# A change to a kernel

A Trainium2 kernel in raw Bass for eight cores. Each change is traced through the code before it is run; then its result is given, and at the end why.

## The reference

~~~python
import numpy as np
import jax
import jax.numpy as jnp
def _softmax(x, axis=-1):
    return jax.nn.softmax(x, axis=axis)
def _gelu(x):
    return jax.nn.gelu(x, approximate=True)
def _silu(x):
    return jax.nn.silu(x)
def _sigmoid(x):
    return jax.nn.sigmoid(x)
def _layernorm(x, axis=-1, eps=1e-5):
    m = jnp.mean(x, axis=axis, keepdims=True)
    v = jnp.var(x, axis=axis, keepdims=True)
    return (x - m) / jnp.sqrt(v + eps)
def _scatter_add(tgt, idx, src, axis=0):
    return tgt.at[idx].add(src)
def _segment_sum(src, seg, n):
    return jax.ops.segment_sum(src, seg, n)
kernel_name = 'mk_conv_seq_d1_conv_nchw192_8aa788'
def setup_inputs(seed: int = 0):
    np.random.seed(seed)
    _w = jnp.asarray
    def _rec_inputs():
        import jax
        import jax.numpy as jnp
        _gk = jax.random.key(seed)
        x = -0.0001538 + 1 * jax.random.normal(jax.random.fold_in(_gk, 1), (8, 192, 64, 64), jnp.float32)
        return x
    x = _rec_inputs()
    def _L0_conv_setup():
        import jax, jax.numpy as jnp
        import numpy as np
        LATENT = 96
        RDK = LATENT ** 0.5
        key = jax.random.key(seed)
        k1, k2, k3, k4, k5 = jax.random.split(key, 5)
        B, C, H, W = (8, 192, 64, 64)
        x = jax.random.normal(k1, (B, C, H, W), dtype=jnp.float32)
        Wt = jax.random.normal(k2, (3 * LATENT, C), dtype=jnp.float32) * 0.05
        bt = jax.random.normal(k3, (3 * LATENT,), dtype=jnp.float32) * 0.05
        Wd = jax.random.normal(k4, (C, LATENT), dtype=jnp.float32) * 0.05
        bd = jax.random.normal(k5, (C,), dtype=jnp.float32) * 0.05
        return {'x': x, 'Wt': Wt, 'bt': bt, 'Wd': Wd, 'bd': bd}
    _L0_conv_all = _L0_conv_setup()
    _L0_conv_in = {k: v for k, v in _L0_conv_all.items() if k in ('Wt', 'bt', 'Wd', 'bd', )}
    del _L0_conv_all
    return {
        "x": x,
        "L0_conv_Wt": _L0_conv_in["Wt"],
        "L0_conv_bt": _L0_conv_in["bt"],
        "L0_conv_Wd": _L0_conv_in["Wd"],
        "L0_conv_bd": _L0_conv_in["bd"],
    }
def reference(x, L0_conv_Wt, L0_conv_bt, L0_conv_Wd, L0_conv_bd):
    import jax
    import jax.numpy as jnp
    def _L0_conv_ref(x, Wt, bt, Wd, bd):
        import jax, jax.numpy as jnp
        import numpy as np
        LATENT = 96
        RDK = LATENT ** 0.5
        B, C, H, W = x.shape
        N = H * W
        t = jnp.einsum('bchw,oc->bohw', x, Wt) + bt[None, :, None, None]
        Q = t[:, :LATENT]
        V = t[:, LATENT:2 * LATENT]
        K = t[:, 2 * LATENT:]
        Qf = Q.reshape(B, LATENT, N)
        Vf = V.reshape(B, LATENT, N)
        Kf = K.reshape(B, LATENT, N)
        score = jnp.einsum('bcq,bck->bqk', Qf, Kf) / jnp.asarray(RDK, x.dtype)
        index = jax.nn.softmax(score, axis=1)
        out = jnp.einsum('bcq,bqk->bck', Vf, index).reshape(B, LATENT, H, W)
        out = jnp.einsum('bchw,oc->bohw', out, Wd) + bd[None, :, None, None]
        return out + x
    def _gn(v, G=32, eps=1e-5):
        B_, C_, H_, W_ = v.shape
        g = v.reshape(B_, G, C_ // G, H_, W_)
        m = jnp.mean(g, axis=(2, 3, 4), keepdims=True)
        s = jnp.var(g, axis=(2, 3, 4), keepdims=True)
        return ((g - m) / jnp.sqrt(s + eps)).reshape(v.shape)
    def _ln_c(v, eps=1e-6):
        m = jnp.mean(v, axis=1, keepdims=True)
        s = jnp.var(v, axis=1, keepdims=True)
        return (v - m) / jnp.sqrt(s + eps)
    def _ln_t(v, eps=1e-5):
        m = jnp.mean(v, axis=-1, keepdims=True)
        s = jnp.var(v, axis=-1, keepdims=True)
        return (v - m) / jnp.sqrt(s + eps)
    def _to_tokens(v):
        B_, C_, H_, W_ = v.shape
        return v.reshape(B_, C_, H_ * W_).transpose(0, 2, 1)
    def _from_tokens(t, like):
        B_, C_, H_, W_ = like.shape
        return t.transpose(0, 2, 1).reshape(B_, C_, H_, W_)
    x = _L0_conv_ref(x, L0_conv_Wt, L0_conv_bt, L0_conv_Wd, L0_conv_bd)
    return x
_drawn_inputs = setup_inputs
def setup_inputs(seed=0):
    import zlib
    import numpy as np
    out = dict(_drawn_inputs(seed))
    spreads = {}
    factors = {'L0_conv_Wt': 4.226}
    for name, (base, spread) in spreads.items():
        noise = np.random.default_rng([zlib.crc32(name.encode()), seed]).standard_normal(out[name].shape)
        drawn = base * np.exp(spread * noise) if base else spread * noise
        out[name] = jnp.asarray(drawn.astype(out[name].dtype))
    for name, factor in factors.items():
        out[name] = (out[name] * factor).astype(out[name].dtype)
    return out
~~~

## The kernel

This version passes the check below. Parts that the changes do not touch are left out, as marked.

~~~python
from contextlib import ExitStack
import numpy as np
import concourse.bass as bass
import concourse.mybir as mybir
from concourse.bass_utils import run_bass_kernel_spmd
F32 = mybir.dt.float32
F32R = mybir.dt.float32r
F16 = mybir.dt.float16
I32 = mybir.dt.int32
ALU = mybir.AluOpType
ACT = mybir.ActivationFunctionType
AX = mybir.AxisListType
P = 128
CHUNK = 512
def attention_conv_kernel(nc, x, x_parts, w_parts, wd, identity, out):
    C, N = x.shape
    L = wd.shape[0] - 1
    W3 = 3 * L
    R = C - P
    BIAS_LO = R + 32
    RB = BIAS_LO + 1
    HALVES = 2
    CH = C // HALVES
    CHUNKS = N // CHUNK
    QT = N // P
    KT = CHUNK // P
    MAXES = KT * CHUNKS
    V2 = 2 * L + 1
    ACC_STRIDE = CHUNK // 2
    HALF = CHUNK // 2
    END_ORDER = (1, 0)
    SCALE = float(L) ** -0.5
    P_SCALE_LOG = 10
    P_SHIFT = P_SCALE_LOG * float(np.log(2.0))
    QK_TOP_LOG = 11
    V_TOP_LOG = 14
    ROW_LOG = 15
    LS = L + 2
    LEAST = 2.0 ** -40
    EXPONENT_BITS = 0x7F800000
    KINDS = "qvk"
    S_RING = 3
    M_RING = 2
    P_RING = 5
    LAG = 2
    FIRST_QB = 2
    PASSES = [(0, 0, KT * FIRST_QB), (0, KT * FIRST_QB, QT)] + [(c, 0, QT) for c in range(1, CHUNKS)]
    LAST_PASS = len(PASSES) - 1
    BASE = [sum(end - first for _, first, end in PASSES[:p]) for p in range(len(PASSES) + 1)]
    TILES = BASE[-1]
    MAX_BASE = [b for b in BASE]
    PASS_OF = [p for p, (_, first, end) in enumerate(PASSES) for _ in range(first, end)]
    QK = [(name[0], int(name[1:])) for name in "k0 q0 q1 q2 q3 q4 q5 q6 q7 k1 k2 k3 k4 k5 k6 k7".split()]
    FROM_PSUM = 3
    TILE_BANK = {"k0": "s0", "q0": "s1", "q1": "s2", "q2": "a0", "q3": "a1", "q4": "a0", "q5": "a1", "q6": "a0",
                 "q7": "a1"}
    Y_USES = [(name[0], int(name[1:])) for name in "v0 v1 k1 k2 k3 k4 v2 v3 f0 v4 v5 v6 v7 k5 k6 k7".split()]
    Y_AT = {(0, 0): ("k", 2), (0, 2): ("k", 3), (0, 4): ("k", 4), (0, 6): ("v", 2),
            (1, 1): ("v", 3), (1, 5): ("v", 4), (1, 9): ("v", 5), (1, 13): ("v", 6), (1, 17): ("v", 7),
            (1, 21): ("k", 5), (2, 5): ("k", 6), (2, 10): ("k", 7)}
    WD_AT = (1, 19)
    FACTOR_AT = (1, 3)
    EARLY_MAXES = 4
    MAX_AT = []
    for p in range(LAST_PASS):
        pairs = (BASE[p + 1] - BASE[p]) // 2
        first, end = (0, pairs - 1) if p == 0 else (1, pairs - 2)
        start = EARLY_MAXES if p == 0 else 0
        due = BASE[p + 2] - BASE[p + 1] - start
        MAX_AT.append({2 * (first + i): range(start + i * due // (end - first), start + (i + 1) * due // (end - first))
                       for i in range(end - first)})
    JOIN_AT = [2 * (BASE[1] - BASE[0]) // 2 - 1] + [BASE[p + 1] - BASE[p] - 4 for p in range(1, LAST_PASS)]
    def maxima_at(p, r):
        due = MAX_AT[p].get(r - r % 2, ()) if p < LAST_PASS else ()
        return due[r % 2:r % 2 + 1], due[2:] if r % 2 else ()
    POOL_LO = list(range(BASE[1]))
    POOL_BEHIND = {("k", 2): [0], ("k", 3): [1, 2], ("k", 4): [3, 4], ("v", 2): [5, 6]}
    TURN_AT = [QT - 8] * LAST_PASS + [6]
    PROJECT_AT = [[QT - 5, QT - 1]] * LAST_PASS + [[10, 13]]
    y_view = out.rearrange("(h c) n -> c h n", h=HALVES)
    x_view = x.rearrange("(h c) n -> c h n", h=HALVES)
    ctx = ExitStack()
    with ctx:
        def sb(name, shape, dt=F32):
            return ctx.enter_context(nc.sbuf_tensor(name, shape, dt))
        def bank(name):
            return ctx.enter_context(nc.psum_tensor(name, [P, CHUNK], F32))
        def sem(name):
            return ctx.enter_context(nc.semaphore(name))
        x_stage = sb("x_stage", [P, CHUNKS, 2, CHUNK])
        x_hi = sb("x_hi", [P, CHUNKS, 2, CHUNK], F32R)
        x_lo = sb("x_lo", [P, CHUNKS, 2, CHUNK], F32R)
        w_in = sb("w_in", [P, 3, W3])
        wd_in = sb("wd_in", [L + 1, C])
        wa_hi = sb("wa_hi", [P, W3], F32R)
        wa_lo = sb("wa_lo", [P, W3], F32R)
        wb_mix = sb("wb_mix", [P, W3], F32R)
        wb_bias = sb("wb_bias", [RB, W3], F32R)
        wd_hi = sb("wd_hi", [L + 1, C], F32R)
        wd_lo = sb("wd_lo", [L + 1, C], F32R)
        ident = sb("ident", [P, P])
        ones = sb("ones", [P, P])
        x_part_max = sb("x_part_max", [P, CHUNKS])
        w_max = sb("w_max", [P, 3])
        b_max = sb("b_max", [P, 3])
        warm = sb("warm", [P, 1])
        stats = sb("stats", [P, P])
        stat_max = sb("stat_max", [P, 1])
        stat_diag = sb("stat_diag", [P, 7])
        stat_all = sb("stat_all", [P, 7])
        bound = sb("bound", [P, 3])
        inverse_bound = sb("inverse_bound", [P, 3])
        to_half = sb("to_half", [P, 3])
        v_power = sb("v_power", [P, 1])
        s_scale = sb("s_scale", [P, 1])
        q_hi = sb("q_hi", [LS, N], F16)
        q_lo = sb("q_lo", [L, N], F16)
        k_hi = sb("k_hi", [LS, N + CHUNK], F16)
        k_lo = sb("k_lo", [L, N], F16)
        v_all = sb("v_all", [L, N])
        v_ops = sb("v_ops", [P, QT, V2 + 1], F16)
        v_copied = sb("v_copied", [P, KT, L])
        copied = sb("copied", [L, 3, CHUNK])
        part_max = sb("part_max", [P, KT, CHUNKS])
        neg_max = sb("neg_max", [P, KT])
        max_rows = sb("max_rows", [P, 2, KT], F16)
        minus_row = sb("minus_row", [LS, 1], F16)
        first_factor = sb("first_factor", [P, KT])
        acc_first = sb("acc_first", [P, KT, V2])
        p_hi = sb("p_hi", [P, P_RING, CHUNK], F16)
        p_lo = sb("p_lo", [P, P_RING, CHUNK], F16)
        p_full = sb("p_full", [P, 2, CHUNK])
        acc_sb = sb("acc_sb", [P, KT, V2])
        inverse = sb("inverse", [P, KT])
        att = sb("att", [P, KT, L + 1])
        att_hi = sb("att_hi", [L + 1, CHUNK], F32R)
        att_lo = sb("att_lo", [L + 1, CHUNK], F32R)
        y_sb = sb("y_sb", [CH, HALVES, CHUNK])
        wa_in, wb_in, bias_in = (w_in[:, i, :] for i in range(3))
        s_bank = [bank(f"s_bank{i}") for i in range(S_RING)]
        acc_bank = [bank(f"acc_bank{i}") for i in range(2)]
        y_bank = bank("y_bank")
        m_bank = [bank(f"m_bank{i}") for i in range(M_RING)]
        by_name = {"s0": s_bank[0], "s1": s_bank[1], "s2": s_bank[2], "a0": acc_bank[0], "a1": acc_bank[1]}
        end_s_bank = m_bank
        end_turn_bank = [y_bank, m_bank[0]]
        end_y_bank = [s_bank[0:2], [s_bank[2], m_bank[1]]]
        wa_landed = sem("wa_landed")
        wb_landed = sem("wb_landed")
        bias_landed = sem("bias_landed")
        wd_landed = sem("wd_landed")
        ident_in = sem("ident_in")
        bias_rows = sem("bias_rows")
        x_ones_set = sem("x_ones_set")
        columns_set = sem("columns_set")
        w_hi_done = sem("w_hi_done")
        w_lo_done = sem("w_lo_done")
        x_in = [[sem(f"x_in{part}_{j}") for j in range(CHUNKS)] for part in range(2)]
        x_hi_done = sem("x_hi_done")
        xa_lo_done = sem("xa_lo_done")
        xb_lo_done = sem("xb_lo_done")
        x_max_done = sem("x_max_done")
        bound_part = sem("bound_part")
        stat_done = sem("stat_done")
        stat_turned = sem("stat_turned")
        stat_spread = sem("stat_spread")
        scale_step = sem("scale_step")
        v_made = sem("v_made")
        v_out = sem("v_out")
        tile_made = sem("tile_made")
        tile_hi_done = sem("tile_hi_done")
        tile_lo_done = sem("tile_lo_done")
        tile_copied = sem("tile_copied")
        copy_lo_done = sem("copy_lo_done")
        v_turned = sem("v_turned")
        v_hi_done = sem("v_hi_done")
        v_copy_done = sem("v_copy_done")
        v_lo_done = sem("v_lo_done")
        wd_scaled = sem("wd_scaled")
        wd_hi_done = sem("wd_hi_done")
        wd_done = sem("wd_done")
        max_made = sem("max_made")
        max_taken = sem("max_taken")
        max_joined = sem("max_joined")
        max_rows_done = sem("max_rows_done")
        max_row_in = sem("max_row_in")
        keys_again = sem("keys_again")
        factor_made = sem("factor_made")
        factor_done = sem("factor_done")
        first_joined = sem("first_joined")
# ... lines 191 to 220 left out
        HALVES_KNOWN = 7
        S_SCALE_KNOWN = 8
        V_POWER_KNOWN = 9
        def half_cols(a):
            return slice(a * HALF, (a + 1) * HALF)
        def end_sums(s, c0, c1):
            return acc_bank[s // 2][:, (s % 2) * ACC_STRIDE + c0:(s % 2) * ACC_STRIDE + c1]
        def cols(j):
            return slice(j * CHUNK, (j + 1) * CHUNK)
        def pass_cols(p):
            return cols(p)
        def max_cols(p):
            return cols(0 if p <= 1 else p)
        def tile_bank(kind, i):
            name = f"{kind}{i}"
            return by_name[TILE_BANK[name]] if name in TILE_BANK else y_bank
        def wait_qk(eng, kind, i):
            u = QK.index((kind, i))
            if u < FROM_PSUM:
                eng.wait_ge(tile_lo_done, u + 1)
            else:
                eng.wait_ge(copy_lo_done, u - FROM_PSUM + 1)
        def wait_s_free(eng, g):
            if g in POOL_LO:
                eng.wait_ge(p_done, g + 1)
            else:
                eng.wait_ge(p_lo_done, g + 1 - sum(h <= g for h in POOL_LO))
        def wait_p_lo(eng, g):
            if g in POOL_LO:
                eng.wait_ge(pool_lo_done, POOL_LO.index(g) + 1)
            else:
                eng.wait_ge(p_lo_done, g + 1 - sum(h <= g for h in POOL_LO))
        def wait_y_free(eng, kind, i):
            at = Y_USES.index((kind, i))
            if at == 0:
                eng.wait_ge(scale_step, 3)
            elif Y_USES[at - 1][0] == "v":
                eng.wait_ge(v_copy_done, Y_USES[at - 1][1] + 1)
            elif Y_USES[at - 1][0] == "f":
                eng.wait_ge(factor_done, 1)
            else:
                eng.wait_ge(tile_copied, QK.index(Y_USES[at - 1]) - FROM_PSUM + 1)
        block = ctx.enter_context(nc.Block())
        @block.sync
        def _(sp):
            def load_x(j):
                for part in range(2):
                    sp.dma_start(x_stage[:, j, part, :], x_parts[:, part, cols(j)]).then_inc(x_in[part][j], 16)
            def move_max_rows(p):
                sp.wait_ge(max_rows_done, 2 * p + 2)
                for r in range(2):
                    row = k_hi[L + r:L + r + 1, pass_cols(p)].rearrange("o (p t) -> o p t", t=KT)
                    sp.dma_start(row, max_rows[:, r, :]).then_inc(max_row_in, 16)
            def load_x_res(c):
                if c >= 1:
                    sp.wait_ge(y_out, 16 * HALVES * c)
                sp.dma_start(y_sb[:, :, :], x_view[:, :, cols(c)]).then_inc(x_res_in, 16)
            def store_y(c):
                for h in range(HALVES):
                    sp.wait_ge(y_done, HALVES * c + h + 1)
                    sp.dma_start(y_view[:, h, cols(c)], y_sb[:, h, :]).then_inc(y_out, 16)
# ... lines 282 to 323 left out
            def copy_lo(u):
                kind, i = QK[u]
                n = u - FROM_PSUM
                hi, lo = (q_hi, q_lo) if kind == "q" else (k_hi, k_lo)
                at = max_cols(i + 1) if kind == "k" else cols(i)
                pool.wait_ge(tile_copied, n + 1)
                nc.gpsimd.tensor_tensor(lo[:, cols(i)], copied[:, n % 3, :], hi[0:L, at], ALU.subtract)\
                    .then_inc(copy_lo_done, 1)
            def copied_v_lo(i):
                tiles = slice(i * KT, (i + 1) * KT)
                pool.wait_ge(v_copy_done, i + 1)
                nc.gpsimd.tensor_tensor(v_ops[:, tiles, L + 1:V2], v_copied[:, :, :], v_ops[:, tiles, 0:L],
                                        ALU.subtract).then_inc(v_lo_done, 1)
# ... lines 337 to 342 left out
            def pool_lo(g):
                n = POOL_LO.index(g)
                pool.wait_ge(p_done, g + 1)
                nc.gpsimd.tensor_tensor(p_lo[:, g % P_RING, :], p_full[:, n % 2, :], p_hi[:, g % P_RING, :],
                                        ALU.subtract).then_inc(pool_lo_done, 1)
# ... lines 348 to 399 left out
        def _(pe):
            def max_product(p, n):
                number = MAX_BASE[p] + n
                kt, qb = n % KT, PASSES[p][1] // KT + n // KT
                if p <= 1 and kt == 0:
                    pe.wait_ge(tile_hi_done, QK.index(("q", qb)) + 1)
                if p >= 2 and n == 0:
                    pe.wait_ge(tile_hi_done, QK.index(("k", p - 1)) + 1)
                if number < M_RING:
                    pe.wait_ge(v_out, CHUNKS - M_RING + number + 1)
                else:
                    pe.wait_ge(max_taken, number - M_RING + 1)
                k = k_hi[0:L, max_cols(p)].rearrange("l (p t) -> l t p", t=KT)
                nc.tensor.matmul(m_bank[number % M_RING][:, :], k[:, kt, :], q_hi[0:L, cols(qb)],
                                 start=True, stop=True).then_inc(max_made, 1)
            def make_tile(kind, i):
                s = slice(KINDS.index(kind) * L, (KINDS.index(kind) + 1) * L)
                first = (kind, i) == ("v", 0)
                if kind == "v":
                    o = m_bank[i % M_RING][0:L, :]
                    if i >= M_RING:
                        pe.wait_ge(v_out, i - M_RING + 1)
                else:
                    o = tile_bank(kind, i)[0:L, :]
                    if kind == "k" and i >= 1:
                        wait_y_free(pe, kind, i)
                    elif kind == "q" and i >= 4:
                        pe.wait_ge(tile_copied, QK.index(("q", i - 2)) - FROM_PSUM + 1)
                if first:
                    pe.wait_ge(w_hi_done, 1)
                pe.wait_ge(x_hi_done, 2 * i + 1)
                nc.tensor.matmul(o, wa_hi[:, s], x_hi[:, i, 0, :], start=True, stop=False)
                if first:
                    pe.wait_ge(w_lo_done, 1)
                nc.tensor.matmul(o, wa_lo[:, s], x_hi[:, i, 0, :], start=False, stop=False)
                if first:
                    pe.wait_ge(w_lo_done, 2)
                pe.wait_ge(x_hi_done, 2 * i + 2)
                nc.tensor.matmul(o, wb_mix[:, s], x_hi[:, i, 1, :], start=False, stop=False)
                if first:
                    pe.wait_ge(w_lo_done, 3)
                    pe.wait_ge(x_ones_set, 1)
                pe.wait_ge(xb_lo_done, i + 1)
                nc.tensor.matmul(o, wb_bias[:, s], x_lo[0:RB, i, 1, :], start=False, stop=False)
                pe.wait_ge(xa_lo_done, i + 1)
                nc.tensor.matmul(o, wa_hi[:, s], x_lo[:, i, 0, :], start=False, stop=True)\
                    .then_inc(v_made if kind == "v" else tile_made, 1)
            def turn_stats():
                pe.wait_ge(ident_in, 16)
                pe.wait_ge(columns_set, 2)
                pe.wait_ge(stat_done, 5)
                nc.tensor.transpose(y_bank[:, 0:P], stats[:, :], ident[:, :]).then_inc(stat_turned, 1)
            def spread_stats():
                pe.wait_ge(scale_step, 2)
                nc.tensor.matmul(y_bank[:, P:P + 7], ones[:, :], stat_diag[:, :], start=True, stop=True)\
                    .then_inc(stat_spread, 1)
            def turn_v(i):
                pe.wait_ge(v_out, i + 1)
                wait_y_free(pe, "v", i)
                for t in range(KT):
                    q = slice(i * CHUNK + t * P, i * CHUNK + (t + 1) * P)
                    last = nc.tensor.transpose(y_bank[:, t * L:(t + 1) * L], v_all[:, q], ident[0:L, 0:L])
                last.then_inc(v_turned, 1)
            def first_drop():
                wait_y_free(pe, "f", 0)
                for s in range(KT):
                    for p, sign in ((1, q_hi[L:LS, 0:1]), (0, minus_row[L:LS, :])):
                        keys = slice(pass_cols(p).start + s * P, pass_cols(p).start + (s + 1) * P)
                        last = nc.tensor.matmul(y_bank[:, s:s + 1], k_hi[L:LS, keys], sign, start=p == 1, stop=p == 0)
                last.then_inc(factor_made, 1)
            def lo_scores(g):
                p = PASS_OF[g]
                c, first, _ = PASSES[p]
                t = first + g - BASE[p]
                if g >= S_RING:
                    wait_s_free(pe, g - S_RING)
                else:
                    pe.wait_ge(tile_lo_done, g + 1)
                if g == BASE[p]:
                    wait_qk(pe, "k", c)
                    if p == 1:
# ... lines 481 to 487 left out
            def hi_scores(g):
                p = PASS_OF[g]
                t = PASSES[p][1] + g - BASE[p]
                if g == 0:
                    pe.wait_ge(columns_set, 5)
                if g == BASE[p]:
                    pe.wait_ge(max_row_in, 32 * (p + 1))
                q = slice(t * P, (t + 1) * P)
                dst = s_bank[g % S_RING][:, :]
                nc.tensor.matmul(dst, q_hi[:, q], k_hi[:, pass_cols(p)], start=False, stop=True).then_inc(s_made, 1)
            def last_scores():
                pe.wait_ge(max_taken, MAXES * CHUNKS)
                c = CHUNKS - 1
                q = slice((QT - 1) * P, QT * P)
                k_at = pass_cols(LAST_PASS)
                for a in END_ORDER:
                    dst = end_s_bank[a][:, 0:HALF]
                    lo = slice(c * CHUNK + a * HALF, c * CHUNK + (a + 1) * HALF)
                    hi = slice(k_at.start + a * HALF, k_at.start + (a + 1) * HALF)
                    nc.tensor.matmul(dst, q_hi[0:L, q], k_lo[:, lo], start=True, stop=False)
                    nc.tensor.matmul(dst, q_lo[:, q], k_hi[0:L, hi], start=False, stop=False)
                    nc.tensor.matmul(dst, q_hi[:, q], k_hi[:, hi], start=False, stop=True).then_inc(end_s_made, 1)
            def key_sums(g, s):
                p = PASS_OF[g]
                t = PASSES[p][1] + g - BASE[p]
                starts, stops = g == BASE[p], g == BASE[p + 1] - 1
                k = slice(s * P, (s + 1) * P)
                a = (s % 2) * ACC_STRIDE
                hi = (p_hi, V2)
                lo = (p_lo, L + 1)
                for part, (parts, width) in enumerate((hi, lo) if starts else (lo, hi)):
                    last = nc.tensor.matmul(acc_bank[s // 2][:, a:a + width], parts[:, g % P_RING, k],
                                            v_ops[:, t, 0:width], start=(starts and s % 2 == 0 and part == 0),
                                            stop=(stops and s % 2 == 1 and part == 1), skip_group_check=True)
                return last
            def add_pv(g):
                p = PASS_OF[g]
                t = PASSES[p][1] + g - BASE[p]
                if p <= 1 and t % KT == 0:
                    pe.wait_ge(v_lo_done, t // KT + 1)
                if g == 0:
                    pe.wait_ge(tile_copied, QK.index(("q", 7)) - FROM_PSUM + 1)
                if g == BASE[p] and p >= 1:
                    for half in range(2):
                        pe.wait_ge(acc_out[half], p)
                wait_p_lo(pe, g)
                for s in range(KT):
                    last = key_sums(g, s)
                last.then_inc(pv_done, 1)
            def add_last_pv():
                for n, a in enumerate(END_ORDER):
                    pe.wait_ge(end_p_lo_done, n + 1)
                    for s in range(2 * a, 2 * a + 2):
                        last = key_sums(TILES - 1, s)
                    last.then_inc(end_pv_done, 1)
            def turn_att(c):
                pe.wait_ge(att_done, c + 1)
                if c == 0:
                    pe.wait_ge(tile_copied, len(QK) - FROM_PSUM)
                else:
                    pe.wait_ge(y_done, HALVES * c)
                for s in range(KT):
                    last = nc.tensor.transpose(y_bank[0:L + 1, s * P:(s + 1) * P], att[:, s, :], ident[:, :])
                last.then_inc(att_turned, 1)
            def project(c, h):
                if h == 0:
                    pe.wait_ge(att_lo_done, c + 1)
                    if c == 0:
                        pe.wait_ge(wd_done, 1)
                else:
                    pe.wait_ge(y_done, HALVES * c + h)
                s = slice(h * CH, (h + 1) * CH)
                o = y_bank[0:CH, :]
                nc.tensor.matmul(o, wd_hi[:, s], att_hi[:, :], start=True, stop=False)
                nc.tensor.matmul(o, wd_lo[:, s], att_hi[:, :], start=False, stop=False)
                nc.tensor.matmul(o, wd_hi[:, s], att_lo[:, :], start=False, stop=True).then_inc(y_made, 1)
            make_tile("v", 0)
            make_tile("k", 0)
            make_tile("v", 1)
            make_tile("q", 0)
            make_tile("v", 2)
            make_tile("v", 3)
            make_tile("q", 1)
            make_tile("v", 4)
            make_tile("v", 5)
            make_tile("q", 2)
            make_tile("v", 6)
            turn_stats()
            make_tile("q", 3)
            spread_stats()
            make_tile("v", 7)
            max_product(0, 0)
            max_product(0, 1)
            turn_v(0)
            max_product(0, 2)
            make_tile("q", 4)
            max_product(0, 3)
            max_product(0, 4)
            make_tile("q", 5)
            max_product(0, 5)
            max_product(0, 6)
            turn_v(1)
            max_product(0, 7)
            make_tile("q", 6)
            max_product(1, 0)
            max_product(1, 1)
            make_tile("q", 7)
            max_product(1, 2)
            make_tile("k", 1)
            max_product(1, 3)
            for g0 in range(0, TILES, 2):
                p = PASS_OF[g0]
                scored = [g0, g0 + 1]
                if g0 >= TILES - 4:
                    scored = [*scored, TILES - 1, TILES - 2] if g0 == TILES - 4 else []
                for g in scored:
                    r = g - BASE[p]
                    if g == TILES - 1:
                        last_scores()
                        continue
                    lo_scores(g)
                    hi_scores(g)
                    for n in maxima_at(p, r)[0]:
                        max_product(p + 1, n)
                    if (p, r) in Y_AT:
                        kind, i = Y_AT[p, r]
                        if kind == "v":
                            turn_v(i)
                        else:
                            make_tile(kind, i)
                    if (p, r) == FACTOR_AT:
                        first_drop()
                    if p >= 2:
                        if r == TURN_AT[p]:
                            turn_att(p - 2)
                        if r in PROJECT_AT[p]:
                            project(p - 2, PROJECT_AT[p].index(r))
                for g in (g0, g0 + 1):
                    if g >= LAG:
                        add_pv(g - LAG)
                    for n in maxima_at(p, g - BASE[p])[1]:
                        max_product(p + 1, n)
            for g in range(TILES - LAG, TILES - 1):
                add_pv(g)
            add_last_pv()
            for n, a in enumerate(END_ORDER):
                for s in range(2 * a, 2 * a + 2):
                    pe.wait_ge(end_joined, 2 * n + s % 2 + 1)
                    last = nc.tensor.transpose(end_turn_bank[a][0:L + 1, (s % 2) * P:(s % 2 + 1) * P], att[:, s, :],
                                               ident[:, :])
                last.then_inc(end_turned, 1)
            for n, a in enumerate(END_ORDER):
                parts = [(end_y_bank[a][h][0:CH, 0:HALF], slice(h * CH, (h + 1) * CH)) for h in range(HALVES)]
                groups = [parts] if n == 0 else [parts[0:1], parts[1:2]]
                for group in groups:
                    pe.wait_ge(end_hi_done, n + 1)
                    for o, s in group:
                        nc.tensor.matmul(o, wd_hi[:, s], att_hi[:, half_cols(a)], start=True, stop=False)
                        nc.tensor.matmul(o, wd_lo[:, s], att_hi[:, half_cols(a)], start=False, stop=False)
                    pe.wait_ge(end_lo_done, n + 1)
                    for o, s in group:
                        nc.tensor.matmul(o, wd_hi[:, s], att_lo[:, half_cols(a)], start=False, stop=True)\
                            .then_inc(end_made, 1)
        @block.scalar
        def _(act):
            exp_scale = nc.scalar.alloc_register("exp_scale")
            def split_x(j, part):
                act.wait_ge(x_in[part][j], 16)
                nc.scalar.activation(x_hi[:, j, part, :], x_stage[:, j, part, :], ACT.Copy).then_inc(x_hi_done, 1)
            def v_to_sbuf(i):
                act.wait_ge(v_made, i + 1)
                nc.scalar.activation(v_all[:, cols(i)], m_bank[i % M_RING][0:L, :], ACT.Copy).then_inc(v_out, 1)
            def tile_hi(kind, i):
                u = QK.index((kind, i))
                act.wait_ge(tile_made, u + 1)
                kind_at = KINDS.index(kind)
                src = tile_bank(kind, i)[0:L, :]
                dst = q_hi[0:L, cols(i)] if kind == "q" else k_hi[0:L, max_cols(i + 1)]
                scale = to_half[0:L, kind_at:kind_at + 1]
                nc.scalar.activation(dst, src, ACT.Copy, scale=scale).then_inc(tile_hi_done, 1)
                if u >= FROM_PSUM:
                    n = u - FROM_PSUM
                    if n >= 3:
                        act.wait_ge(copy_lo_done, n - 2)
                    nc.scalar.activation(copied[:, n % 3, :], src, ACT.Copy, scale=scale).then_inc(tile_copied, 1)
            def turned_v_hi(i):
                act.wait_ge(v_turned, i + 1)
                src = y_bank[:, 0:KT * L].rearrange("p (t l) -> p t l", t=KT)
                scale = to_half[:, 1:2]
                nc.scalar.activation(v_ops[:, i * KT:(i + 1) * KT, 0:L], src, ACT.Copy, scale=scale)\
                    .then_inc(v_hi_done, 1)
                if i >= 1:
                    act.wait_ge(v_lo_done, i)
                nc.scalar.activation(v_copied[:, :, :], src, ACT.Copy, scale=scale).then_inc(v_copy_done, 1)
            def acc_to_sbuf(p):
                act.wait_ge(pv_done, BASE[p + 1])
                if p >= 2:
                    act.wait_ge(att_done, p - 1)
                dst = acc_sb if p >= 1 else acc_first
                nc.scalar.activation(dst[:, 0:2, :],
                                     acc_bank[0][:, :].rearrange("p (s v) -> p s v", s=2)[:, :, 0:V2], ACT.Copy)\
                    .then_inc(acc_out[0], 1)
            def turned_att_hi(c):
                act.wait_ge(att_turned, c + 1)
                if c >= 1:
                    act.wait_ge(y_made, HALVES * c)
                nc.scalar.activation(att_hi[:, :], y_bank[0:L + 1, :], ACT.Copy).then_inc(att_hi_done, 1)
            def exponentials(g):
                act.wait_ge(s_made, g + 1)
                if g >= P_RING:
                    act.wait_ge(pv_done, g - P_RING + 1)
                s = s_bank[g % S_RING][:, :]
                nc.scalar.activation(p_hi[:, g % P_RING, :], s, ACT.Exp, bias=P_SHIFT, scale=exp_scale)
                if g in POOL_LO:
                    n = POOL_LO.index(g)
                    if n >= 2:
                        act.wait_ge(pool_lo_done, n - 1)
                    full = p_full[:, n % 2, :]
                else:
                    full = s
                nc.scalar.activation(full, s, ACT.Exp, bias=P_SHIFT, scale=exp_scale).then_inc(p_done, 1)
            def last_exponentials():
                g = TILES - 1
                act.wait_ge(pv_done, g - P_RING + 1)
                for n, a in enumerate(END_ORDER):
                    act.wait_ge(end_s_made, n + 1)
                    s = end_s_bank[a][:, 0:HALF]
                    nc.scalar.activation(p_hi[:, g % P_RING, half_cols(a)], s, ACT.Exp, bias=P_SHIFT, scale=exp_scale)
                    nc.scalar.activation(s, s, ACT.Exp, bias=P_SHIFT, scale=exp_scale).then_inc(end_p_done, 1)
            nc.scalar.dma_start(w_in[:, 1, :], w_parts[:, 1, :]).then_inc(wb_landed, 16)
            nc.scalar.dma_start(w_in[R:RB, 2, :], w_parts[R:RB, 2, :]).then_inc(bias_landed, 16)
            act.wait_ge(columns_set, 1)
            nc.scalar.activation(warm[:, :], ones[:, 0:1], ACT.Exp)
            act.wait_ge(wa_landed, 16)
            nc.scalar.activation(wa_hi[:, :], wa_in, ACT.Copy).then_inc(w_hi_done, 1)
            act.wait_ge(wb_landed, 16)
            nc.scalar.activation(wb_mix[:, :], wb_in, ACT.Copy).then_inc(w_hi_done, 1)
            for part in range(2):
                split_x(0, part)
            for j in range(1, CHUNKS):
                for part in range(2):
                    split_x(j, part)
                if j >= 2:
                    v_to_sbuf(j - 2)
            for i in range(CHUNKS - 2, CHUNKS):
                v_to_sbuf(i)
            act.wait_ge(scale_step, HALVES_KNOWN)
            tile_hi("k", 0)
            tile_hi("q", 0)
            tile_hi("q", 1)
            tile_hi("q", 2)
            turned_v_hi(0)
            for i in range(3, 6):
                tile_hi("q", i)
            turned_v_hi(1)
            tile_hi("q", 6)
# ... lines 744 to 747 left out
            for g in range(TILES):
                p = PASS_OF[g]
                r = g - BASE[p]
                if g == TILES - 1:
                    last_exponentials()
# ... lines 753 to 782 left out
        def _(dve):
            def take_max(p, n):
                number = MAX_BASE[p] + n
                kt, qb = n % KT, PASSES[p][1] // KT + n // KT
                dve.wait_ge(max_made, number + 1)
                nc.vector.tensor_reduce(part_max[:, kt, qb:qb + 1], m_bank[number % M_RING][:, :], axis=AX.X,
                                        op=ALU.max).then_inc(max_taken, 1)
            def join_max(p):
                dve.wait_ge(max_taken, MAX_BASE[p + 1])
                nc.vector.tensor_reduce(neg_max[:, :], part_max[:, :, 0:PASSES[p][2] // KT], axis=AX.X, op=ALU.max,
                                        negate=True).then_inc(max_joined, 1)
            def split_max(p):
                dve.wait_ge(max_joined, p + 1)
                if p >= 1:
                    dve.wait_ge(max_row_in, 32 * p)
                nc.vector.tensor_scalar(max_rows[:, 0, :], neg_max[:, :], 2.0 ** -ROW_LOG, None, ALU.mult)\
                    .then_inc(max_rows_done, 1)
                dve.wait_ge(max_rows_done, 2 * p + 1)
                nc.vector.scalar_tensor_tensor(max_rows[:, 1, :], neg_max[:, :], 2.0 ** -ROW_LOG,
                                               max_rows[:, 0, :], ALU.mult, ALU.subtract).then_inc(max_rows_done, 1)
            def x_maximum(j):
                for part in range(2):
                    dve.wait_ge(x_in[part][j], 16)
                nc.vector.tensor_reduce(x_part_max[:, j:j + 1], x_stage[:, j, :, :], axis=AX.XY, op=ALU.max,
                                        apply_absolute_value=True).then_inc(x_max_done, 1)
# ... lines 808 to 821 left out
                    last = nc.vector.tensor_scalar(stats[R:RB, 4 + at:5 + at], b_max[R:RB, at:at + 1], LEAST, less,
                                                   ALU.max, ALU.mult)
                    last.then_inc(stat_done, 1)
            def xb_lo(j):
                dve.wait_ge(x_hi_done, 2 * j + 2)
                nc.vector.tensor_tensor(x_lo[0:R, j, 1, :], x_stage[0:R, j, 1, :], x_hi[0:R, j, 1, :], ALU.subtract)\
                    .then_inc(xb_lo_done, 1)
            def x_all_maximum():
                dve.wait_ge(bound_part, 5)
                dve.wait_ge(x_max_done, CHUNKS)
                nc.vector.tensor_reduce(stats[:, 0:1], x_part_max[:, :], axis=AX.X, op=ALU.max).then_inc(stat_done, 2)
            def find_scales():
                dve.wait_ge(stat_turned, 1)
                nc.vector.tensor_reduce(stat_max[:, :], y_bank[:, 0:P], axis=AX.X, op=ALU.max).then_inc(scale_step, 1)
                dve.wait_ge(scale_step, 1)
                nc.vector.tensor_scalar(stat_diag[:, :], ident[:, 0:7], stat_max[:, 0:1], None, ALU.mult)\
                    .then_inc(scale_step, 1)
                dve.wait_ge(stat_spread, 1)
                nc.vector.tensor_copy(stat_all[:, :], y_bank[:, P:P + 7]).then_inc(scale_step, 1)
                dve.wait_ge(scale_step, 3)
                nc.vector.scalar_tensor_tensor(bound[:, :], stat_all[:, 1:4], stat_all[:, 0:1], stat_all[:, 4:7],
                                               ALU.mult, ALU.add).then_inc(scale_step, 1)
                dve.wait_ge(scale_step, 4)
                nc.vector.tensor_scalar(bound[:, :].bitcast(I32), bound[:, :].bitcast(I32), EXPONENT_BITS, None,
                                        ALU.bitwise_and).then_inc(scale_step, 1)
                dve.wait_ge(scale_step, 5)
                nc.vector.reciprocal(inverse_bound[:, :], bound[:, :]).then_inc(scale_step, 1)
                dve.wait_ge(scale_step, 6)
                nc.vector.tensor_scalar(to_half[:, :], inverse_bound[:, :], 2.0 ** QK_TOP_LOG, None, ALU.mult)\
                    .then_inc(scale_step, 1)
                nc.vector.scalar_tensor_tensor(s_scale[:, :], bound[:, 0:1], SCALE * 2.0 ** (-2 * QK_TOP_LOG),
                                               bound[:, 2:3], ALU.mult, ALU.mult).then_inc(scale_step, 1)
                nc.vector.tensor_scalar(v_power[:, :], bound[:, 1:2], 2.0 ** -QK_TOP_LOG, None, ALU.mult)\
                    .then_inc(scale_step, 1)
            def held_lo(kind, i):
                u = QK.index((kind, i))
                hi, lo = (q_hi, q_lo) if kind == "q" else (k_hi, k_lo)
                kind_at = KINDS.index(kind)
                dve.wait_ge(tile_hi_done, u + 1)
                nc.vector.scalar_tensor_tensor(lo[:, cols(i)], tile_bank(kind, i)[0:L, :],
                                               to_half[0:L, kind_at:kind_at + 1], hi[0:L, cols(i)], ALU.mult,
                                               ALU.subtract).then_inc(tile_lo_done, 1)
            def acc_to_sbuf(p):
                dve.wait_ge(pv_done, BASE[p + 1])
                if p >= 2:
                    dve.wait_ge(att_done, p - 1)
                dst = acc_sb if p >= 1 else acc_first
                nc.vector.tensor_copy(dst[:, 2:4, :],
                                      acc_bank[1][:, :].rearrange("p (s v) -> p s v", s=2)[:, :, 0:V2])\
                    .then_inc(acc_out[1], 1)
            def invert(c):
                if c == 0:
                    dve.wait_ge(first_added, 1)
                else:
                    for half in range(2):
                        dve.wait_ge(acc_out[half], c + 2)
                nc.vector.reciprocal(inverse[:, :], acc_sb[:, :, L]).then_inc(inverse_done, 1)
            def turned_att_lo(c):
                dve.wait_ge(att_hi_done, c + 1)
                nc.vector.tensor_tensor(att_lo[:, :], y_bank[0:L + 1, :], att_hi[:, :], ALU.subtract)\
                    .then_inc(att_lo_done, 1)
            def add_x(c, h):
                if h == 0:
                    dve.wait_ge(x_res_in, 16 * (c + 1))
                dve.wait_ge(y_made, HALVES * c + h + 1)
                nc.vector.tensor_tensor(y_sb[:, h, :], y_bank[0:CH, :], y_sb[:, h, :], ALU.add).then_inc(y_done, 1)
            def lo_exponentials(g):
                dve.wait_ge(p_done, g + 1)
                nc.vector.tensor_tensor(p_lo[:, g % P_RING, :], s_bank[g % S_RING][:, :], p_hi[:, g % P_RING, :],
                                        ALU.subtract).then_inc(p_lo_done, 1)
            def last_lo_exponentials():
                g = TILES - 1
                for n, a in enumerate(END_ORDER):
                    dve.wait_ge(end_p_done, n + 1)
                    nc.vector.tensor_tensor(p_lo[:, g % P_RING, half_cols(a)], end_s_bank[a][:, 0:HALF],
                                            p_hi[:, g % P_RING, half_cols(a)], ALU.subtract).then_inc(end_p_lo_done, 1)
            nc.vector.memset(wb_bias[R:BIAS_LO, :].bitcast(F32), 0.0).then_inc(bias_rows, 1)
            dve.wait_ge(w_hi_done, 1)
            nc.vector.tensor_tensor(wa_lo[:, :], wa_in, wa_hi[:, :], ALU.subtract).then_inc(w_lo_done, 1)
            dve.wait_ge(wb_landed, 16)
            dve.wait_ge(bias_rows, 1)
            nc.vector.tensor_copy(wb_bias[0:R, :], wb_in[0:R, :]).then_inc(bias_rows, 1)
            dve.wait_ge(bias_landed, 16)
            for row in (R, BIAS_LO):
                nc.vector.tensor_copy(wb_bias[row:row + 1, :], bias_in[row:row + 1, :]).then_inc(bias_rows, 1)
            dve.wait_ge(w_hi_done, 2)
            nc.vector.tensor_tensor(wb_mix[R:P, :], wb_in[R:P, :], wb_mix[R:P, :], ALU.subtract).then_inc(w_lo_done, 1)
            dve.wait_ge(bias_rows, 4)
            nc.vector.tensor_tensor(wb_bias[BIAS_LO:RB, :], bias_in[BIAS_LO:RB, :], wb_bias[BIAS_LO:RB, :],
                                    ALU.subtract).then_inc(w_lo_done, 1)
            for j in range(CHUNKS - 1):
                if j == 0:
                    dve.wait_ge(x_ones_set, 1)
                xb_lo(j)
                x_maximum(j)
                if j == 1:
                    weight_bounds()
            x_maximum(CHUNKS - 1)
            x_all_maximum()
            xb_lo(CHUNKS - 1)
            find_scales()
            held_lo("k", 0)
            take_max(0, 0)
            take_max(0, 1)
            held_lo("q", 0)
            for n in range(2, KT * FIRST_QB):
                take_max(0, n)
            join_max(0)
            split_max(0)
            held_lo("q", 1)
            for n in range(EARLY_MAXES):
                take_max(1, n)
            for g in range(TILES):
                p = PASS_OF[g]
                r = g - BASE[p]
                for behind in maxima_at(p, r):
                    for n in behind:
                        take_max(p + 1, n)
                if r == LAG - 1 and p >= 1:
                    acc_to_sbuf(p - 1)
                if g == TILES - 1:
                    last_lo_exponentials()
                elif g not in POOL_LO:
                    lo_exponentials(g)
                if p < LAST_PASS and r == JOIN_AT[p]:
                    join_max(p + 1)
                    split_max(p + 1)
                if p >= 2:
                    if r == LAG + 1:
                        invert(p - 2)
                    if r == TURN_AT[p]:
                        turned_att_lo(p - 2)
                    if r in PROJECT_AT[p]:
                        add_x(p - 2, PROJECT_AT[p].index(r))
            dve.wait_ge(att_done, CHUNKS - 1)
            for n, a in enumerate(END_ORDER):
                dve.wait_ge(end_pv_done, n + 1)
                sums = acc_bank[a][:, :].rearrange("p (s v) -> p s v", s=2)[:, :, L]
                nc.vector.reciprocal(inverse[:, 2 * a:2 * a + 2], sums).then_inc(end_inverse_done, 1)
            dve.wait_ge(end_inverse_done, 1)
            for s in range(2 * END_ORDER[0], 2 * END_ORDER[0] + 2):
                nc.vector.tensor_scalar(att[:, s, :], end_sums(s, 0, L + 1), inverse[:, s:s + 1], None, ALU.mult)\
                    .then_inc(end_scaled, 1)
            for n, a in enumerate(END_ORDER):
                for s in range(2 * a, 2 * a + 2):
                    if n == 0:
                        dve.wait_ge(end_scaled, s % 2 + 1)
                    else:
                        dve.wait_ge(end_scaled_2, 2)
                    nc.vector.scalar_tensor_tensor(att[:, s, 0:L], end_sums(s, L + 1, V2), inverse[:, s:s + 1],
                                                   att[:, s, 0:L], ALU.mult, ALU.add).then_inc(end_joined, 1)
            for n, a in enumerate(END_ORDER):
                dve.wait_ge(end_hi_done, n + 1)
                nc.vector.tensor_tensor(att_lo[:, half_cols(a)], end_turn_bank[a][0:L + 1, 0:HALF],
                                        att_hi[:, half_cols(a)], ALU.subtract).then_inc(end_lo_done, 1)
            dve.wait_ge(x_res_in, 16 * CHUNKS)
            for n, a in enumerate(END_ORDER):
                for h in range(HALVES):
                    dve.wait_ge(end_made, HALVES * n + h + 1)
                    nc.vector.tensor_tensor(y_sb[:, h, half_cols(a)], end_y_bank[a][h][0:CH, 0:HALF],
                                            y_sb[:, h, half_cols(a)], ALU.add).then_inc(end_done, 1)
def build_program(C, N, L):
    nc = bass.Bass("TRN2", target_bir_lowering=False)
    shapes = {"x": [C, N], "x_parts": [P, 2, N], "w_parts": [P, 3, 3 * L], "wd": [L + 1, C], "identity": [P, P]}
    args = [nc.dram_tensor(n, s, F32, kind="ExternalInput").ap() for n, s in shapes.items()]
    out = nc.dram_tensor("y", [C, N], F32, kind="ExternalOutput").ap()
    attention_conv_kernel(nc, *args, out)
    return nc
def in_parts(rows):
    return np.stack([rows[:P], np.concatenate([rows[P:], rows[P:]])], axis=1)
def kernel(x, L0_conv_Wt, L0_conv_bt, L0_conv_Wd, L0_conv_bd):
    x = np.asarray(x)
    w, bt, wd, bd = (np.asarray(a) for a in (L0_conv_Wt, L0_conv_bt, L0_conv_Wd, L0_conv_bd))
    B, C, H, W = x.shape
    pixels = np.ascontiguousarray(x.reshape(B, C, H * W))
    bias = np.broadcast_to(bt, (P, 1, bt.shape[0]))
    shared = {
        "w_parts": np.ascontiguousarray(np.concatenate([in_parts(w.T), bias], axis=1)),
        "wd": np.ascontiguousarray(np.concatenate([wd.T, bd[None]])),
        "identity": np.eye(P, dtype=np.float32),
    }
    in_maps = [{"x": pixels[b], "x_parts": np.ascontiguousarray(in_parts(pixels[b])), **shared} for b in range(B)]
    nc = build_program(C, H * W, wd.shape[1])
    r = run_bass_kernel_spmd(nc, in_maps, core_ids=list(range(B)))
    return np.stack([core["y"] for core in r.results]).reshape(B, C, H, W)
~~~

## The check

Each version is built for the chip and then run in the instruction-level simulator with its race detector on. The run must end, and the outputs must be finite and agree with the reference within bounds. A version can fail by a data race, a semaphore race, a deadlock, NaN or inf, wrong values, a read of memory that it has not written, or a refusal by the build. The simulator fills memory that was never written with NaN and refuses most reads of bytes that still belong to an earlier tile.

## Change 1, to the kernel above

~~~diff
--- before.py
+++ after.py
@@ -72,7 +72,9 @@
     JOIN_AT = [2 * (BASE[1] - BASE[0]) // 2 - 1] + [BASE[p + 1] - BASE[p] - 4 for p in range(1, LAST_PASS)]
     def maxima_at(p, r):
         due = MAX_AT[p].get(r - r % 2, ()) if p < LAST_PASS else ()
-        return due[r % 2:r % 2 + 1], due[2:] if r % 2 else ()
+        if p == 0:
+            return (due[0:1], due[1:2], due[2:3]) if r % 2 == 0 else (due[3:4], due[4:5], due[5:])
+        return due[r % 2:r % 2 + 1], (), due[2:] if r % 2 else ()
     POOL_LO = list(range(BASE[1]))
     POOL_BEHIND = {("k", 2): [0], ("k", 3): [1, 2], ("k", 4): [3, 4], ("v", 2): [5, 6]}
     TURN_AT = [QT - 8] * LAST_PASS + [6]
@@ -615,6 +617,8 @@
                             turn_v(i)
                         else:
                             make_tile(kind, i)
+                    for n in maxima_at(p, r)[1]:
+                        max_product(p + 1, n)
                     if (p, r) == FACTOR_AT:
                         first_drop()
                     if p >= 2:
@@ -625,7 +629,7 @@
                 for g in (g0, g0 + 1):
                     if g >= LAG:
                         add_pv(g - LAG)
-                    for n in maxima_at(p, g - BASE[p])[1]:
+                    for n in maxima_at(p, g - BASE[p])[2]:
                         max_product(p + 1, n)
             for g in range(TILES - LAG, TILES - 1):
                 add_pv(g)
~~~

### Trace

1. The diff in order.
 - Hunk 1: `maxima_at` returns three slices. For p == 0 they are `due[0:1]`, `due[1:2]`, `due[2:3]` on even r and `due[3:4]`, `due[4:5]`, `due[5:]` on odd r. Other passes get an empty middle slice.
 - Hunk 2: PE issues slice [1] after the `Y_AT` work. It touches m_bank, max_made and max_taken.
 - Hunk 3: the loop around `add_pv` takes slice [2].
 - DVE text is unchanged, but `for behind in maxima_at(p, r)` now walks three slices.

2. Constants: CHUNKS 8, QT 32, KT 4, BASE = 0, 8, 32, 64, ..., TILES 256. For p = 0, `pairs` = 4, (first, end) = (0, 3), start = 4 and due = 20. So MAX_AT[0] = {0: 4..9, 2: 10..16, 4: 17..23}. Each n appears once across the six slices, so none is lost or doubled. At r = 6 and 7 the slices are empty.

3. Do other passes change? For p >= 1 slice [0] and slice [2] equal the former pair and slice [1] is empty. Their order stands.

4. Do PE and DVE agree on order in pass 0? DVE at r=0 takes 4, 5, 6 and at r=1 takes 7, 8, 9. PE finishes both g of `scored` first: r=0 issues 4, 5 and r=1 issues 7, 8. Only then does `for g in (g0, g0 + 1)` issue 6, then 9. PE order is 4, 5, 7, 8, 6, 9. The orders differ, while `number = MAX_BASE[p] + n` is tied to n on both sides.

5. Counters by hand, number = 8 + n.
 - Before the loop, numbers 8..11 are made (max_made = 12).
 - n=4: number 12, bank 0, max_made 13. n=5: number 13, bank 1, max_made 14.
 - n=7: number 15, waits max_taken >= 14 (take 13 done), writes bank 1, max_made 15.
 - DVE take of n=6: number 14, `wait_ge(max_made, 15)` is met by n=7's product. It reads bank 0, still n=4's scores, and stores them at part_max[:, 2, 3]. max_taken 15.
 - n=8: number 16, waits >= 15, writes bank 0, max_made 16. DVE takes n=7 from bank 1 correctly.
 - n=6: number 14, waits only >= 13, overwrites bank 0, max_made 17.
 - DVE take of n=8 waits 17 and reads n=6's scores into part_max[:, 0, 4].
 - n=9: number 17, bank 1, waits >= 16, correct.

6. Is this a deadlock? n=8 needs take 14, which n=7 released. DVE at g=0 needs n=7, which stands behind scores for g=1 and `make_tile("k", 2)`. Those rest on tile_lo_done and ACT/Pool copies, with no DVE work of g=0; lines of lo_scores are left out and do not carry the verdict. The ring moves on.

7. Is it a bank race? Take 14 reads bank 0 before n=8 writes it (max_taken >= 15). n=6 follows n=8 on PE, and the Trainium skill's TensorE page states that matmuls complete in program order. Take 16 reads after max_made 17, while n=9 is in bank 1. No unordered pair appears. All max_made increments come from PE in order.

8. Middle group: PE 10, 11, 13, 14, 12, 15, 16. Slot 12 (kt 0, qb 5) reads n=10's data and slot 14 (kt 2, qb 5) reads n=12's. n=13 reads q5 before n=12's kt == 0 wait; `make_tile("q", 7)` already waited for the q5 copy, which ACT issues after q5's tile_hi. Closed.

9. Last group: PE 17, 18, 20, 21, 19, 22, 23. Slot 19 (kt 3, qb 6) gets n=17's data, slot 21 (kt 1, qb 7) gets n=19's. Counts end at 32 on both sides, so pass 2 starts as before.

10. Does a wrong maximum matter, given softmax cancels it? join_max(1) reduces part_max[:, :, 0:8], so six (kt, qb) blocks of 512 queries are replaced by other scores. The same maximum serves numerator and sum, so a mild error cancels. The limit is fp16 `p_hi`: P_SHIFT places the maximum at 2^10, and fp16 ends near 2^16, so an excess above ln 64, about 4.16, overflows.

11. Size of scores: Wt deviation is 0.05 * 4.226 = 0.211, t deviation is about sqrt(192) * 0.211 = 2.9, score deviation about 8.6. The gap at the top of 4096 draws averages about 8.6 / 4.1 = 2.1. A key's maximum falls in a given lost block about one time in nine, and then exceeds the rest by 4.16 about one time in seven: some 1.5 percent. With 6 * 128 = 768 lost entries per core, about ten keys per core overflow.

12. Consequence: `p_hi` is inf, p_lo = finite - inf = -inf, and `key_sums` adds both into acc_bank, giving NaN for those keys. It reaches acc_sb, att and the output in chunk 0.

13. Weighing: the permuted order is certain, quiet to semaphores and banks, and harmful through fp16 overflow in pass 1. Mere wrong values would need no key to overflow, or a saturating conversion. The forecast is inf or NaN on the way.

Verdict before the run: it produces NaN or inf (chance of passing: 6 in 100).

### Result

The version produced NaN or inf.

~~~text
NonfiniteError: p_hi has 2 nonfinite elements, 0.0030517578125%
~~~

## Trying a fix

Steps 4, 5 and 10 found this fault. The two nonfinite elements of `p_hi`, 2 of 128 * 512, are the predicted overflow. The new slices in `maxima_at` set it off. A repair must make PE issue order equal DVE take order, keeping the middle slot.

~~~diff
--- before.py
+++ after.py
@@ -74,5 +74,5 @@
         due = MAX_AT[p].get(r - r % 2, ()) if p < LAST_PASS else ()
         if p == 0:
-            return (due[0:1], due[1:2], due[2:3]) if r % 2 == 0 else (due[3:4], due[4:5], due[5:])
+            return (due[0:1], due[1:2], ()) if r % 2 == 0 else (due[2:3], due[3:4], due[4:])
         return due[r % 2:r % 2 + 1], (), due[2:] if r % 2 else ()
     POOL_LO = list(range(BASE[1]))
~~~

PE now issues 4, 5, 6, 7 with the scores and 8, 9 after the second `add_pv`; DVE takes 4 to 9 in that order. The later groups run 10 to 16 and 17 to 23 the same way, so `max_made` still ends at 32. DVE has no `lo_exponentials` in pass 0, so earlier products should close no wait cycle. The residual risk is in left-out lines, and it looks small. Chance of passing: 93 in 100.

The patched version passed the check.

The pass confirms that ascending n on both engines removes the overflow; the patched version was not run on a chip. The patch cures the fault and keeps the middle slot. In the first group the words "after the second `add_pv`" do not fit: `g >= LAG` is false for g = 0 and 1, so 8 and 9 follow the scores with no `add_pv` before them. In the two later groups it gives up the product that the change issued between the two `add_pv` calls, since the even third slice is now empty. Reordering only the DVE walk to PE's order would not work: the take of n=7 would wait for `max_made` 16, which n=8 makes, while n=8 waits for `max_taken` 15, which that take makes. `number` would also have to follow the place in the issue order on both engines. The "residual risk" was a guess at left-out lines.

## Why change 1 failed

Rule, from the code: `number = MAX_BASE[p] + n` fixes bank and wait threshold, but `max_made` only counts, so both engines must go through n in ascending order. Before the change they did: slice [0] held one item per r, and `due[2:]` came only at odd r, last on both engines.

A chip would reduce the same stale banks, since matmuls complete in program order by the Trainium skill's TensorE page; its fp16 overflow result was not run.

The trace in hindsight. The forecast was right, by the right cause. Steps 4 and 5 decided it: the two orders, and the count of 15 met by n=7. Steps 5, 8 and 9 recount correctly, giving six wrong slots: 6, 8, 12, 14, 19, 21.

Step 11 is loose in "about one time in nine". A block is 512 of 4096 queries, so a key's maximum falls in a given block one time in eight. One in nine fits only the chance that the lost block beats the eight blocks that `join_max` reduces for the key, the stale block read in its place among them. With its one in seven that gives about 1.6 percent, or near 12 of 768 entries, so "about ten" is somewhat low; all of these are estimates. The result settles that overflow occurs and that the simulator's conversion gives a nonfinite value; it leaves the total over all tiles open. Step 12's NaN in the output was not reached. Step 6 leaned on the partly omitted `lo_scores`, without effect on the verdict; the patched version ran to its end with the middle slot kept.

To carry over. When a change regroups items that two engines walk against a counting semaphore, write out the full issue order on each engine, including any loop that runs after both tiles of a pair, and check that the nth increment belongs to the item whose index sets the threshold and bank.
